# A change to a kernel

A Trainium2 kernel in raw Bass for eight cores. Each change is traced through the code before it is run; then its result is given, and at the end why.

## The inputs

From the reference program:

~~~python
kernel_name = 'mk_macaron_d1_jaxref_1024_1448ea'
def setup_inputs(seed: int = 0):
    np.random.seed(seed)
    _w = jnp.asarray
    def _L0_attn_setup():
        import jax, jax.numpy as jnp
        import numpy as np
        DIM = 1024
        DIM_HEAD = 128
        HEADS = 8
        DIM_INNER = DIM_HEAD * HEADS
        key = jax.random.key(seed)
        k_x, k_qkv, k_out = jax.random.split(key, 3)
        x = jax.random.normal(k_x, (2, 2048, DIM), dtype=jnp.float32)
        gamma = jnp.ones((DIM,), dtype=jnp.float32)
        w_qkv = jax.random.uniform(k_qkv, (DIM_INNER * 3, DIM), dtype=jnp.float32, minval=-1.0, maxval=1.0) / np.sqrt(DIM)
        w_out = jax.random.uniform(k_out, (DIM, DIM_INNER), dtype=jnp.float32, minval=-1.0, maxval=1.0) / np.sqrt(DIM_INNER)
        return {'x': x, 'gamma': gamma, 'w_qkv': w_qkv, 'w_out': w_out}
    _L0_attn_in = _L0_attn_setup()
    def _L0_ffn_setup():
        import jax, jax.numpy as jnp
        import numpy as np
        LORA_DIM = 16
        LORA_TOKEN_INDEX = 1
        B, S, D, H = (4, 2048, 1024, 4096)
        key = jax.random.key(seed)
        ks = jax.random.split(key, 6)
        x = jax.random.normal(ks[0], (B, S, D), dtype=jnp.float32)
        W1 = jax.random.normal(ks[1], (H, D), dtype=jnp.float32) * 0.02
        b1 = jnp.zeros((H,), dtype=jnp.float32)
        W2 = jax.random.normal(ks[2], (D, H), dtype=jnp.float32) * 0.02
        b2 = jnp.zeros((D,), dtype=jnp.float32)
        scale = jnp.asarray(0.001, dtype=jnp.float32)
        return {'x': x, 'W1': W1, 'b1': b1, 'W2': W2, 'b2': b2, 'scale': scale}
    _L0_ffn_in = _L0_ffn_setup()
    _d = {
        "L0_attn_x": _L0_attn_in["x"],
        "L0_attn_gamma": _L0_attn_in["gamma"],
        "L0_attn_w_qkv": _L0_attn_in["w_qkv"],
        "L0_attn_w_out": _L0_attn_in["w_out"],
        "L0_ffn_W1": _L0_ffn_in["W1"],
        "L0_ffn_b1": _L0_ffn_in["b1"],
        "L0_ffn_W2": _L0_ffn_in["W2"],
        "L0_ffn_b2": _L0_ffn_in["b2"],
        "L0_ffn_scale": _L0_ffn_in["scale"],
    }
    _x0 = _d["L0_attn_x"]
    _d["L0_attn_x"] = jax.random.normal(jax.random.fold_in(jax.random.key(seed), 1), (16, 2048, 1024), dtype=_x0.dtype)
    del _x0
    return _d
~~~

## The kernel

This version passes the check below. Parts that the changes do not touch are left out, as marked.

~~~python
import contextlib
import numpy as np
import ml_dtypes
import concourse.bass as bass
import concourse.mybir as mybir
F32 = mybir.dt.float32
BF16 = mybir.dt.bfloat16
AF = mybir.ActivationFunctionType
ALU = mybir.AluOpType
AX = mybir.AxisListType
bfnp = ml_dtypes.bfloat16
DM = 1024
S = 2048
BPC = 2
H = 4096
CC = 8
HC = 32
# ... lines 18 to 24 left out
LN_EPS = 1e-5
QO0, K0, V0 = 0, 5 * S, 8 * S
NSLAB = 24
SLABW = 4096
SM_B1, SM_GAM, SM_B2, SM_SCALE, SM_W = 0, HC, HC + CC, HC + 2 * CC, HC + 2 * CC + 1
# ... lines 30 to 48 stand in the diff
        self.sem, self.step, self.known = sem, step, known
        self.seen, self.n = {}, 0
    def up(self, key):
        self.n += self.step
        self.seen[key] = self.n
        return self.step
    def at(self, key):
        return self.known[key] if self.known is not None else 1
COMPUTE_SIGS = (
# ... lines 58 to 64 stand in the diff
def fresh(st, seq, ti):
    return ti == 0 and not (st == "f1" and seq > 0)
def quads(st, seq, ti):
# ... lines 68 to 77 stand in the diff
    return st == "f1" and seq == 0 and n0 < NT
def applied_by_pool(st, seq, n0, cc):
    return cold(st, seq, n0) and 4 <= cc < 7
# ... lines 81 to 88 left out
def weight_uses():
    out = []
    for seq in range(BPC):
        for st in ("f1", "at", "f2"):
# ... lines 93 to 96 left out
            for ti in range(2):
                for q in range(8):
                    out.append((("w1", st, seq, ti, q), q))
                for oc in range(8):
                    out.append((("w2", st, seq, ti, oc), 8 + oc))
    return out
USES = weight_uses()
USE_NO = {name: n for n, (name, _) in enumerate(USES)}
FEED = [n for n, (name, _) in enumerate(USES) if name[0] != "at"]
# ... lines 106 to 112 stand in the diff
FIRST += [("q", 0, 3), ("k", 0, 3)] + [("v", 0, t) for t in range(12, 16)]
LATER = [("q", 1, 3), ("k", 1, 3)]
LATER += [(kind, h, nb) for kind, h in (("q", 2), ("k", 2), ("q", 3), ("k", 3), ("q", 4), ("k", 4)) for nb in range(4)]
LATER += [("v", 1, t) for t in range(16)]
PART0 = [("p0", qb, oc) for qb in (2, 3) for oc in range(CC)]
for _h in range(5, HEADS):
    LATER += [(kind, _h, nb) for kind in "qk" for nb in range(4)]
# ... lines 120 to 128 stand in the diff
    def __init__(self):
        self.items, self.now, self.due, self.open, self.norm_at = [], 0.0, [], False, 0.0
    def settle(self):
        later, held = [], False
        for t, item in sorted(self.due, key=lambda d: d[0]):
            if t <= self.now and not (self.open and item[0] in ("norm", "bound")) and not (held and item[0] == "sq"):
                self.items.append(item)
            else:
                held = held or item[0] == "norm"
# ... lines 138 to 177 left out
    for ui, (h, qb) in enumerate(UNITS):
# ... lines 179 to 220 left out
def emit(tables):
    nc = bass.Bass("TRN2", target_bir_lowering=False)
    C = host_constants()
# ... lines 224 to 226 left out
    smallh = nc.dram_tensor("smallh", [128, SM_W], F32, kind="ExternalInput").ap()
    evd = nc.dram_tensor("evd", [2, 2, 16, DM], BF16, kind="Internal").ap()
    consts = {k: nc.inline_tensor(v, name=k).ap() for k, v in C.items()}
    with contextlib.ExitStack() as ctx:
        def sb(name, shape, dtype):
            return ctx.enter_context(nc.sbuf_tensor(name, shape, dtype))
        R = sb("R", [128, CC * S], F32)
        arena = sb("arena", [128, HC * NT], BF16)
        xn = sb("xn", [128, CC * S], BF16)
# ... lines 236 to 242 left out
        ev = [sb(f"ev{i}", [128, 512], BF16) for i in range(2)]
# ... lines 244 to 246 left out
        small = sb("small", [128, SM_W], F32)
        b2half = sb("b2half", [128, CC], F32)
        ident = sb("ident", [128, 128], BF16)
        meanb = sb("meanb", [128, 128], BF16)
        onesb = sb("onesb", [128, 128], BF16)
        meanf = sb("meanf", [128, 128], F32)
        partb = sb("partb", [128, 128], BF16)
        tri = sb("tri", [128, 128], BF16)
        cols = sb("cols", [128, 6], F32)
        nrm = sb("nrm", [128, 2], F32)
        nrd = sb("nrd", [128, 8], F32)
        nrx = sb("nrx", [128, 4], F32)
# ... lines 259 to 265 left out
        evt = [pb[:, 1024 * i: 1024 * (i + 1)].bitcast(F32) for i in range(4)]
        ps = [ctx.enter_context(nc.psum_tensor(f"ps{i}", [128, 512], F32)) for i in range(8)]
        p7b = ps[7][:, :].bitcast(BF16)
        g = {}
        for name in COMPUTE_SIGS:
            g[name] = Sig(ctx.enter_context(nc.semaphore(name=name)), 1, tables.get(name))
        for name in DMA_SIGS:
            g[name] = Sig(ctx.enter_context(nc.semaphore(name=name)), 16, tables.get(name))
        def rsl(cc, t0, w=512):
            return R[:, cc * S + t0: cc * S + t0 + w]
        def xsl(st, cc, n0, w=512):
            slot = (n0 // 512) if st == "at" else (n0 // 512) % 2
            c0 = slot * 4096 + cc * 512 + n0 % 512
# ... lines 279 to 281 left out
        def r_ready(e, st, seq, n0, cc):
# ... lines 283 to 290 left out
            else:
                qb = n0 // 512
                if qb < 2:
# ... lines 294 to 299 stand in the diff
        def evicter(kind, h):
            return "proj_evd" if h >= (1 if kind == "v" else 2) else "proj_ev"
# ... lines 302 to 311 left out
        def four_squares(st, seq, n0):
            return n0 < NT and st != "at" and fresh(st, seq, 0)
        def sq_place(st, seq, n0, cc):
            if four_squares(st, seq, n0):
                return xn[:, 4096 + (cc % 4) * 512: 4608 + (cc % 4) * 512]
            return sqt[:, (cc % 2) * 512:(cc % 2 + 1) * 512]
# ... lines 318 to 324 stand in the diff
            return oddc[(2 * seq + (st == "f2")) % 2]
        def released(n):
            name = USES[n][0]
            if name[0] == "w1":
# ... lines 329 to 343 left out
        def tensor_program(pe):
            freed = {}
            def bank_free(b):
                if b in freed:
                    name, key = freed[b]
                    pe.wait_ge(g[name].sem, g[name].at(key))
            def ln_mean(st, seq, n0):
                k = (st, seq, n0)
                src, _, _, b, _ = ln_places(st, n0)
                bank_free(b)
                if pool_sum(st, seq, n0):
                    pe.wait_ge(g["addp"].sem, g["addp"].at((k, 6)))
                else:
                    pe.wait_ge(g["add"].sem, g["add"].at((k, 6)))
                pe.matmul(ps[b][:, :], meanf[:, :], src[:, :], start=True, stop=True).then_inc(
                    g["sum_mm"].sem, g["sum_mm"].up(k))
                freed[b] = ("sub", (k, CC - 1))
            def ln_square(st, seq, n0, cc):
                k = (st, seq, n0)
                b = ln_places(st, n0)[4]
                if cc == 0:
                    bank_free(b)
                pe.wait_ge(g["sq"].sem, g["sq"].at((k, cc)))
                pe.matmul(ps[b][:, :], meanb[:, :], sq_place(st, seq, n0, cc), start=(cc == 0), stop=(cc == CC - 1)).then_inc(g["sq_mm"].sem, g["sq_mm"].up((k, cc)))
                freed[b] = ("var", k)
            def turn_tokens(st, seq):
                pe.wait_ge(g["tok"].sem, g["tok"].at((st, seq)))
                bank_free(7)
                for cc in range(CC):
                    i = pe.transpose(p7b[0:16, cc * 128:(cc + 1) * 128], tk[:, cc * 16:(cc + 1) * 16], ident[:, :])
                i.then_inc(g["tr_mm"].sem, g["tr_mm"].up((st, seq)))
                freed[7] = ("lq_ev", (st, seq))
# ... lines 376 to 384 stand in the diff
                    return
                a, b = norms
                for k, n1 in ((a, 1), (b, 6)):
                    if n in (n1, n1 + 1) and t in (1, 2):
                        c = 4 * (n - n1) + 2 * (t - 1)
                        ln_square(*k, c)
# ... lines 391 to 405 left out
            def ffn(st, seq):
                f = (st, seq)
                for ti in range(2):
                    t0 = ti * NT
                    base = USE_NO[("w1", st, seq, ti, 0)]
                    for n, (q, nh) in enumerate(quads(st, seq, ti)):
# ... lines 412 to 418 stand in the diff
                            for i in range(4):
                                if c0 == 0:
                                    bank_free(i)
                                for cc in range(c0, c1):
                                    if i == 0 and cc % 4 == 0:
                                        pe.wait_ge(g["wbt"].sem, g["wbt"].at((use, cc // 4)))
# ... lines 425 to 429 left out
                                if c1 == CC:
                                    m.then_inc(g["h_mm"].sem, g["h_mm"].up((f, ti, q, nh, i)))
# ... lines 432 to 437 left out
                    for n in range(16):
                        oc, nh = n // 2, n % 2
# ... lines 440 to 443 left out
                        pe.wait_ge(g["gelu"].sem, g["gelu"].at((f, ti, 7, nh, 3)))
                        for k in range(HC):
                            if k % 16 == 0:
                                pe.wait_ge(g["wbt"].sem, g["wbt"].at((use, k // 16)))
                            m = pe.matmul(ps[b][:, :], wt[:, k * 128:(k + 1) * 128], h_act(k // 4 + 8 * (k % 4), nh),
                                          start=(k == 0), stop=(k == HC - 1))
                            if k % 8 == 7:
                                if k == HC - 1:
                                    m.then_inc(g["w2_mm"].sem, g["w2_mm"].up((f, ti, oc, nh)))
                                w2_side(st, seq, ti, n, k // 8)
                        freed[b] = ("w2_ev", (f, ti, oc, nh))
            def start():
# ... lines 456 to 461 stand in the diff
            def attn(seq):
                wo = {}
                def out_projection(qb, oc, b, f0, f1, first, last):
# ... lines 465 to 473 left out
                    if last and f1 == HPH:
                        m.then_inc(g["op_mm"].sem, g["op_mm"].up((seq, "p0", qb, oc)))
                        freed[b] = ("resa", (seq, "p0", qb, oc))
                    elif last:
                        m.then_inc(g["op_mm"].sem, g["op_mm"].up((seq, qb, oc)))
                        freed[b] = ("ope" if tail_on_pool(qb, oc) else "resa", (seq, qb, oc))
                pe.wait_ge(g["late"].sem, g["late"].at("all"))
                turn, scoring, groups = 0, False, 0
                for item in SCHED:
# ... lines 483 to 486 left out
                    if what == "proj":
# ... lines 488 to 495 left out
                            pe.wait_ge(g["xnd"].sem,
                                       g["xnd"].at(("at", seq, (nb // 4 if kind == "v" else nb) * 512, CC - 1)))
                        for cc in range(4 * half, 4 * half + 4):
# ... lines 499 to 501 left out
                            else:
                                c0 = cc * 512 + (h % 4) * 128
# ... lines 504 to 529 left out
                    elif what == "bound":
# ... lines 531 to 533 left out
                        pe.matmul(ps[b][:, 0:8], meanf[:, :], nrd[:, :], start=True, stop=True).then_inc(
# ... lines 535 to 553 left out
                    elif what == "pv":
                        _, h, qb, kt, gi, ui = item
                        w0 = 128 * max(0, kt - 4 * qb)
                        ob, p0 = 3 + ui % 2, (gi % 8) * 512
# ... lines 558 to 566 left out
                    elif what == "sum":
# ... lines 568 to 570 left out
                        for j in range(4):
                            kt = 4 * batch + j
                            w0 = 128 * max(0, kt - 4 * qb)
                            p0 = ((gi - 3 + j) % 8) * 512
# ... lines 575 to 577 left out
                            else:
                                m = pe.matmul(ps[5][32 * j:32 * j + 32, w0:512], onesb[:, 0:32],
                                              pb[:, p0 + w0:p0 + 512], start=(batch == 0), stop=(batch == qb))
                        m.then_inc(g["rs_mm"].sem, g["rs_mm"].up((seq, ui, batch)))
# ... lines 582 to 605 stand in the diff
                ffn("f1", seq)
                attn(seq)
                ffn("f2", seq)
        def scalar_program(act):
            held = {}
# ... lines 611 to 613 left out
            def ln_square(st, seq, n0, cc):
                k = (st, seq, n0)
                r_ready(act, st, seq, n0, cc)
                slot = f"xq{cc % 4}" if four_squares(st, seq, n0) else f"sqt{cc % 2}"
                free(slot)
                act.activation(sq_place(st, seq, n0, cc), rsl(cc, n0), AF.Square).then_inc(g["sq"].sem, g["sq"].up((k, cc)))
                held[slot] = [("sq_mm", (k, cc))]
            def ln_musq(st, seq, n0):
                k = (st, seq, n0)
                _, mus, _, b, _ = ln_places(st, n0)
                if mus is tA:
                    free("tA")
                act.wait_ge(g["sum_mm"].sem, g["sum_mm"].at(k))
                act.activation(mus[:, :], ps[b][:, :], AF.Square).then_inc(g["musq"].sem, g["musq"].up(k))
            def ln_rstd(st, seq, n0):
# ... lines 629 to 633 left out
                act.activation(dev[:, :], mus[:, :], AF.Ln, bias=cols[:, 1:2] if st == "at" else cols[:, 0:1]).then_inc(
# ... lines 635 to 639 left out
            def ln_squares(st, seq, n0, cc0=0, cc1=CC):
                for cc in range(cc0, cc1):
                    ln_square(st, seq, n0, cc)
            def tokens(st, seq):
                lt = lt_place(st, seq)
# ... lines 645 to 648 left out
                act.copy(lt, p7b[0:16, :]).then_inc(g["lt_ev"].sem, g["lt_ev"].up((st, seq)))
                free(f"odd{(2 * seq + (st == 'f2')) % 2}")
                odd = tk[:, :].rearrange("p (c t) -> p c t", c=CC)[:, :, 1:16:2].rearrange("p c i -> p i c")
                act.mul(odd_at(st, seq)[:, :].rearrange("p (i c) -> p i c", c=CC), odd, scol).then_inc(
# ... lines 653 to 655 left out
                act.dma_start(evd[par][0], lt).then_inc(g["evw"].sem, g["evw"].up((st, seq)))
                if not fresh(st, seq, 0):
                    act.wait_ge(g["evw"].sem, g["evw"].at((st, seq)))
                act.copy(sqt[0:16, :].rearrange("t (b s o) -> t b s o", b=2, s=4),
                         p7b[0:16, :].rearrange("t (b o s) -> t b s o", b=2, s=4)).then_inc(
                    g["lq_ev"].sem, g["lq_ev"].up((st, seq)))
                act.wait_ge(g["lq_ev"].sem, g["lq_ev"].at((st, seq)))
# ... lines 663 to 684 stand in the diff
                mean_copy(st, seq, 512)
                ln_rstd(st, seq, 512)
            def mean_copy(st, seq, n0):
                act.copy(evt[n0 // 512][:, :], ps[ln_places(st, n0)[3]][:, :]).then_inc(
                    g["mcopy"].sem, g["mcopy"].up((st, seq, n0)))
            def ffn(st, seq):
                f = (st, seq)
                for ti in range(2):
                    for n, (q, nh) in enumerate(quads(st, seq, ti)):
                        for i in range(4):
                            hc = 4 * q + i
                            act.wait_ge(g["h_mm"].sem, g["h_mm"].at((f, ti, q, nh, i)))
                            act.activation(h_act(hc, nh), ps[i][:, :], AF.Gelu, bias=b1c[:, hc:hc + 1]).then_inc(
                                g["gelu"].sem, g["gelu"].up((f, ti, q, nh, i)))
                    norms = next_norms(st, seq, ti)
                    for n in range(16):
                        oc, nh = n // 2, n % 2
                        act.wait_ge(g["w2_mm"].sem, g["w2_mm"].at((f, ti, oc, nh)))
                        if n == 0 and st == "f2" and ti == 0:
                            act.wait_ge(g["resp"].sem, g["resp"].at((seq, 3, CC - 1)))
                        if n >= 2:
                            act.wait_ge(g["res"].sem, g["res"].at((seq, st, oc - 1, ti * NT + nh * 512)))
                        act.activation(evt[n % 2][:, :], ps[n % 4][:, :], AF.Identity, scale=0.5,
                                       bias=b2half[:, oc:oc + 1]).then_inc(
                            g["w2_ev"].sem, g["w2_ev"].up((f, ti, oc, nh)))
# ... lines 710 to 735 left out
            def attn(seq):
                act.wait_ge(g["res"].sem, g["res"].at((seq, "f1", CC - 1, S - 512)))
                turn, scoring, groups = 0, False, 0
                for item in SCHED:
# ... lines 740 to 744 left out
                    if what == "proj" and item[4] == 1:
# ... lines 746 to 759 left out
                        if groups == 2:
                            ln_musq("at", seq, 1536)
                        if groups == 5:
                            ln_rstd("at", seq, 1536)
                        groups += 1
# ... lines 765 to 770 stand in the diff
                            act.wait_ge(g["rs_mm"].sem, g["rs_mm"].at((seq, ui, qb)))
                        else:
                            act.wait_ge(g["comb"].sem, g["comb"].at((seq, ui)))
                        act.activation(rec[:, :], ps[5][:, :], AF.Ln).then_inc(g["take"].sem, g["take"].up((seq, ui)))
# ... lines 775 to 777 left out
                    elif what == "root":
                        h = item[1]
                        act.wait_ge(g["nprod"].sem, g["nprod"].at((seq, h, 1)))
                        act.activation(nrx[:, 3:4], nrx[:, 2:3], AF.Ln, scale=float(DM * DM), bias=cols[:, 1:2]).then_inc(
                            g["nln"].sem, g["nln"].up((seq, h)))
                        act.wait_ge(g["nln"].sem, g["nln"].at((seq, h)))
                        act.activation(nrx[:, 3:4], nrx[:, 3:4], AF.Exp, scale=0.5).then_inc(
                            g["nsqrt"].sem, g["nsqrt"].up((seq, h)))
                    elif what == "s":
                        _, h, qb, kt, gi, ui = item
                        w0 = 128 * max(0, kt - 4 * qb)
                        p0 = (gi % 8) * 512
# ... lines 790 to 794 left out
                        act.activation(pb[:, p0 + w0:p0 + 512], ps[S_BANK[gi % 3]][:, w0:512], AF.Exp,
                                       bias=negm[:, h:h + 1]).then_inc(g["exp"].sem, g["exp"].up((seq, gi)))
# ... lines 797 to 821 stand in the diff
                    front("f1", 0)
                ffn("f1", seq)
                attn(seq)
                ffn("f2", seq)
        def vector_program(dve):
            held = {}
# ... lines 828 to 830 left out
            def ln_add(st, seq, n0, j):
                k = (st, seq, n0)
                t = ln_places(st, n0)[0]
                if j == 0 and st != "at":
                    r_ready(dve, st, seq, n0, 0)
                if j == 0 or st == "at" or cold(st, seq, n0):
                    r_ready(dve, st, seq, n0, j + 1)
                if j == 0:
                    if t is tB:
                        free("tB")
                        held["tB"] = [("sum_mm", k)]
                    else:
                        free("tC")
                    i = dve.tensor_add(t[:, :], rsl(0, n0), rsl(1, n0))
                else:
                    dve.wait_ge(g["add"].sem, g["add"].at((k, j - 1)))
                    i = dve.tensor_add(t[:, :], t[:, :], rsl(j + 1, n0))
                i.then_inc(g["add"].sem, g["add"].up((k, j)))
# ... lines 849 to 851 left out
            def ln_var(st, seq, n0):
# ... lines 853 to 856 left out
                dve.tensor_sub(mus[:, :], ps[b][:, :], mus[:, :]).then_inc(g["var"].sem, g["var"].up(k))
            def ln_one(st, seq, n0, cc):
                k = (st, seq, n0)
                _, _, dev, b, _ = ln_places(st, n0)
                if cc == 0:
                    dve.wait_ge(g["rstd"].sem, g["rstd"].at(k))
                    free("tB")
                    free("xn")
                t = tB if cc % 2 == 0 else tA
                mine = [c for c in range(cc) if c % 2 == cc % 2 and not applied_by_pool(st, seq, n0, c)]
                if mine:
                    dve.wait_ge(g["xnd"].sem, g["xnd"].at((st, seq, n0, mine[-1])))
                dve.tensor_sub(t[:, :], rsl(cc, n0), ps[b][:, :]).then_inc(g["sub"].sem, g["sub"].up((k, cc)))
                dve.wait_ge(g["sub"].sem, g["sub"].at((k, cc)))
                if st == "at":
                    i = dve.scalar_tensor_tensor(xsl(st, cc, n0), t[:, :], gamc[:, cc:cc + 1], dev[:, :], ALU.mult,
                                                 ALU.mult)
                else:
                    i = dve.tensor_mul(xsl(st, cc, n0), t[:, :], dev[:, :])
                i.then_inc(g["xnd"].sem, g["xnd"].up((st, seq, n0, cc)))
                held["tB"] = [("xnd", (st, seq, n0, CC - 1))]
                if dev is tC:
                    held["tC"] = [("xnd", (st, seq, n0, CC - 1))]
# ... lines 880 to 896 left out
            def make(n, half):
                kind, st, seq, ti, j = USES[n][0]
                if half == 0:
                    if even_on_pe(n):
                        dve.wait_ge(g["even_mm"].sem, g["even_mm"].at(n))
                    else:
                        dve.wait_ge(g[f"ev{n % 2}"].sem, g[f"ev{n % 2}"].at(n))
                    dve.wait_ge(g["odd"].sem, g["odd"].at((st, seq)))
                    if n >= 3:
                        name, key = released(n - 3)
                        dve.wait_ge(g[name].sem, g[name].at(key))
                dve.wait_ge(g[f"fl{half}"].sem, g[f"fl{half}"].at(n))
                odd = odd_at(st, seq)
                i0 = j // 2 + (4 if kind == "w2" else 0)
                for k in range(4):
                    cc = half * 4 + k
                    i = dve.scalar_tensor_tensor(wb[n % 3][:, cc * 512:(cc + 1) * 512], even_place(n)[:, :],
                                                 odd[:, i0 * 8 + cc: i0 * 8 + cc + 1],
                                                 F[half][:, k * 512:(k + 1) * 512], ALU.mult, ALU.add)
                i.then_inc(g["wbt"].sem, g["wbt"].up((n, half)))
            def make_slab(n):
                make(n, 0)
                make(n, 1)
            def w2_side(st, seq, ti, n):
# ... lines 921 to 947 left out
                if ahead < len(USES) and USES[ahead][0][0] != "at":
                    make(ahead, n % 2)
            def ffn(st, seq):
                f = (st, seq)
                for ti in range(2):
                    t0 = ti * NT
                    base = USE_NO[("w1", st, seq, ti, 0)]
                    if fresh(st, seq, ti):
                        if not cold(st, seq, 512):
                            ln_var(st, seq, 512)
                            make_slab(base + 1)
                        else:
                            make(base + 1, 0)
                            ln_one(st, seq, 512, 0)
                            make(base + 1, 1)
                        ln_apply(st, seq, 512, 1 if cold(st, seq, 512) else 0)
# ... lines 964 to 967 left out
                    for n in range(16):
                        oc, nh = n // 2, n % 2
                        n0 = t0 + nh * 512
                        dve.wait_ge(g["w2_ev"].sem, g["w2_ev"].at((f, ti, oc, nh)))
                        dve.tensor_add(rsl(oc, n0), rsl(oc, n0), evt[n % 2][:, :]).then_inc(
                            g["res"].sem, g["res"].up((seq, st, oc, n0)))
                        w2_side(st, seq, ti, n)
            def start():
# ... lines 976 to 981 left out
                ln_one("f1", 0, 0, 2)
                ln_one("f1", 0, 0, 3)
                make(0, 1)
                ln_var("f1", 0, 512)
                ln_one("f1", 0, 0, 7)
# ... lines 987 to 992 stand in the diff
                    ln_one("at", seq, 1024, cc)
                    if cc == 2:
# ... lines 995 to 1000 stand in the diff
                    if what == "s" and not scoring:
                        scoring, turn = True, 0
                    if what in ("op", "p0", "norm", "bound"):
                        rot = (6, 7) if scoring else (0, 1, 2)
                        b = rot[turn % len(rot)]
                    if what == "proj" and item[4] == 1:
# ... lines 1007 to 1009 left out
                        if evicter(kind, h) == "proj_evd":
# ... lines 1011 to 1018 left out
                            else:
                                c0 = kcol(h, nb * 512) if kind == "k" else vcol(h, nb)
# ... lines 1021 to 1028 left out
                    elif what == "sq":
# ... lines 1030 to 1034 left out
                        c0 = qcol(h, nb) if kind == "q" else kcol(h, nb * 512)
                        dve.tensor_mul(nsq[nb], arena[:, c0:c0 + 512], arena[:, c0:c0 + 512]).then_inc(
                            g["nsq"].sem, g["nsq"].up((seq, kind, h, nb)))
                    elif what == "norm":
# ... lines 1039 to 1042 left out
                        dve.reduce_max(nrm[:, w:w + 1], ps[b][:, :], AX.X).then_inc(
                            g["nmax"].sem, g["nmax"].up((seq, kind, h)))
                        dve.wait_ge(g["nmax"].sem, g["nmax"].at((seq, kind, h)))
                        if kind == "q" and held.get("nrd"):
                            dve.wait_ge(g["bnd_mm"].sem, g["bnd_mm"].at(held["nrd"]))
                        dve.tensor_scalar_mul(nrd[:, 4 * w:4 * w + 4], cols[:, 2:6], nrm[:, w:w + 1]).then_inc(
                            g["nmask"].sem, g["nmask"].up((seq, kind, h)))
                        held["nrd"] = (seq, h)
                    elif what == "bound":
# ... lines 1052 to 1054 left out
                        dve.reduce_max(nrx[:, 0:2], ps[b][:, 0:8].rearrange("p (w j) -> p w j", j=4), AX.X).then_inc(
                            g["nprod"].sem, g["nprod"].up((seq, h, 0)))
                        dve.wait_ge(g["nprod"].sem, g["nprod"].at((seq, h, 0)))
                        dve.tensor_mul(nrx[:, 2:3], nrx[:, 0:1], nrx[:, 1:2]).then_inc(
# ... lines 1059 to 1066 left out
                    elif what == "split":
                        _, h, qb, ui = item
                        dve.wait_ge(g["rs_mm"].sem, g["rs_mm"].at((seq, ui, qb)))
                        dve.tensor_copy(hi, ps[5][:, :]).then_inc(g["hi"].sem, g["hi"].up((seq, ui)))
                        dve.wait_ge(g["hi"].sem, g["hi"].at((seq, ui)))
                        dve.tensor_sub(lo, ps[5][:, :], hi).then_inc(g["lo"].sem, g["lo"].up((seq, ui)))
                    elif what == "out":
# ... lines 1074 to 1077 left out
                        dve.wait_ge(g["pv_mm"].sem, g["pv_mm"].at((seq, LAST_G[ui])))
                        dve.tensor_mul(arena[:, o0:o0 + 512], ps[3 + ui % 2][:, :], rec[:, :]).then_inc(
                            g["oaev"].sem, g["oaev"].up((seq, ui)))
# ... lines 1081 to 1097 stand in the diff
                ffn("f1", seq)
                attn(seq)
                ffn("f2", seq)
        def gpsimd_program(pool):
            held = {}
            def attn_load(n):
                sig, key = released(n - 3)
                pool.wait_ge(g[sig].sem, g[sig].at(key))
                ld = g[f"wc{n % 3}"]
                pool.dma_start(wb[n % 3][:, :], wall[USES[n][1]], max_dma_last_dim=4096).then_inc(ld.sem, ld.up(n))
            def ln_add(st, seq, n0, j):
                k = (st, seq, n0)
                t = ln_places(st, n0)[0]
                if cold(st, seq, n0) and j == 0:
                    r_ready(pool, st, seq, n0, 0)
                r_ready(pool, st, seq, n0, j + 1)
                if j == 0:
                    if st == "f2":
                        pool.wait_ge(g["nrm_mm"].sem, g["nrm_mm"].at((seq, "k", HEADS - 1)))
                    i = pool.tensor_add(t[:, :], rsl(0, n0), rsl(1, n0))
                else:
                    pool.wait_ge(g["addp"].sem, g["addp"].at((k, j - 1)))
                    i = pool.tensor_add(t[:, :], t[:, :], rsl(j + 1, n0))
                i.then_inc(g["addp"].sem, g["addp"].up((k, j)))
            def ln_apply(st, seq, n0):
                dev = ln_places(st, n0)[2]
                pool.wait_ge(g["mcopy"].sem, g["mcopy"].at((st, seq, n0)))
                pool.wait_ge(g["rstd"].sem, g["rstd"].at((st, seq, n0)))
                if n0 > 0:
                    pool.wait_ge(g["even_mm"].sem, g["even_mm"].at(1))
                    pool.wait_ge(g["evw"].sem, g["evw"].at((st, seq)))
                for cc in range(CC):
                    if applied_by_pool(st, seq, n0, cc):
                        t = evt[2]
                        if held.get("t"):
                            pool.wait_ge(g["xnp"].sem, g["xnp"].at(held["t"]))
                        pool.tensor_sub(t[:, :], rsl(cc, n0), evt[n0 // 512][:, :]).then_inc(
                            g["subp"].sem, g["subp"].up((st, seq, n0, cc)))
                        pool.wait_ge(g["subp"].sem, g["subp"].at((st, seq, n0, cc)))
                        pool.tensor_mul(xsl(st, cc, n0), t[:, :], dev[:, :]).then_inc(
# ... lines 1138 to 1143 stand in the diff
                ln_apply("f1", 0, 512)
            def attn(seq):
                first = USE_NO[("at", seq, 0, 2)]
                slab_of = {("at", seq, hh, m): n for n, (name, _) in enumerate(USES) for hh in range(2) for m in range(4)
# ... lines 1148 to 1150 left out
                pool.wait_ge(g["late"].sem, g["late"].at("all"))
                for item in SCHED:
# ... lines 1153 to 1159 left out
                    elif what == "s" and item[3] >= 4 * item[2]:
                        _, h, qb, kt, gi, ui = item
                        c0 = (gi % 8) * 512 + 128 * (kt - 4 * qb)
                        pool.wait_ge(g["exp"].sem, g["exp"].at((seq, gi)))
                        pool.tensor_mul(pb[:, c0:c0 + 128], pb[:, c0:c0 + 128], tri[:, :]).then_inc(
                            g["mask"].sem, g["mask"].up((seq, gi)))
# ... lines 1166 to 1178 stand in the diff
                for ti in range(2):
                    if seq + 1 == BPC and ti == 1:
                        continue
                    for oc in range(CC):
                        pool.wait_ge(g["res"].sem, g["res"].at((seq, "f2", oc, ti * NT + 512)))
# ... lines 1184 to 1195 left out
        def sync_program(sp):
# ... lines 1197 to 1203 left out
            def even_load(k, n):
                kind, st, seq, ti, j = USES[n][0]
                par, t, q = (2 * seq + (st == "f2")) % 2, 2 * (j // 2), 0
                sig = g["evw"]
                if kind == "w2":
                    t, q, sig = t + 8, 1, g["evq"]
                sp.wait_ge(sig.sem, sig.at((st, seq)))
                before = [m for m in FEED[:k] if m % 2 == n % 2 and not even_on_pe(m)]
                if before:
                    sp.wait_ge(g["wbt"].sem, g["wbt"].at((before[-1], 1)))
                ld = g[f"ev{n % 2}"]
                sp.dma_start(ev[n % 2][:, :],
                             evd[par][q][t:t + 1, (j % 2) * 512:(j % 2 + 1) * 512].broadcast_to([128, 512])).then_inc(
                    ld.sem, ld.up(n))
            x_block(0)
            for k, n in enumerate(FEED):
# ... lines 1220 to 1244 stand in the diff
                    n0 = NT + nh * 512
                    sp.wait_ge(g["res"].sem, g["res"].at((BPC - 1, "f2", oc, n0)))
                    sp.dma_start(outT[BPC - 1][oc][:, n0:n0 + 512], rsl(oc, n0)).then_inc(last.sem, last.up((oc, nh)))
            sp.wait_ge(last.sem, last.n)
# ... lines 1249 to 1285 left out
    for core in range(x.shape[0] // BPC):
# ... lines 1287 to 1295 left out
    return np.ascontiguousarray(np.concatenate(outs, axis=0))
# ... lines 1297 to 1302 left out
~~~

## The check

Each version is built for the chip and then run in the instruction-level simulator with its race detector on. The run must end, and the outputs must be finite and agree with the reference within bounds. A version can fail by a data race, a semaphore race, a deadlock, NaN or inf, wrong values, a read of memory that it has not written, or a refusal by the build. The simulator fills memory that was never written with NaN and refuses most reads of bytes that still belong to an earlier tile.

## Change 1, to the kernel above

~~~diff
--- before.py
+++ after.py
@@ -30,19 +30,13 @@
 def host_constants():
     c = {}
     c["ident_bf"] = np.eye(128, dtype=bfnp)
-    c["mean_bf"] = np.full((128, 128), 1.0 / DM, bfnp)
-    c["ones_bf"] = np.ones((128, 128), bfnp)
-    c["part_bf"] = np.full((128, 128), 1.0 / 32, bfnp)
-    c["mean_f32"] = np.full((128, 128), 1.0 / DM, np.float32)
     j = np.arange(128)[None, :]
     k = np.arange(128)[:, None]
     c["tri_bf"] = np.where(j >= k, 1.0, 0.0).astype(bfnp)
-    cols = np.zeros((128, 6), np.float32)
-    cols[:, 0] = LN_EPS
-    cols[:, 1] = 1e-30
+    mask = np.zeros((128, 4), np.float32)
     for i in range(4):
-        cols[32 * i, 2 + i] = 1.0
-    c["cols_f32"] = cols
+        mask[32 * i, i] = 1.0
+    c["mask_f32"] = mask
     return c
 class Sig:
     def __init__(self, sem, step, known):
@@ -58,7 +52,7 @@
     "sum_mm", "sq_mm", "tr_mm", "even_mm", "h_mm", "w2_mm", "proj_mm", "nrm_mm", "s_mm", "rs_mm", "pv_mm", "op_mm",
     "sq", "musq", "lnv", "rstd", "lt_ev", "odd", "gelu", "w2_ev", "proj_ev", "proj_evd", "nsq", "bnd_mm", "nmask", "nln", "nsqrt", "exp", "b2h",
     "add", "var", "sub", "xnd", "res", "nmax", "nprod", "nneg", "recip", "hi", "lo", "comb", "take", "oaev", "mask", "tsub", "tok", "lq_ev", "addp", "ope", "resp", "resa", "wbt",
-    "warm", "mcopy", "subp", "xnp",
+    "cst", "warm", "mcopy", "subp", "xnp",
 )
 DMA_SIGS = ("ini", "late", "xp0", "xp1", "xp2", "xp3", "xr0", "xr1", "xr2", "xr3", "evw", "evq", "ev0", "ev1", "xs2", "fl0", "fl1", "wc0", "wc1", "wc2", "last") + tuple(
     f"xl{i}" for i in range(8)) + tuple(f"st{i}" for i in range(8))
@@ -68,10 +62,10 @@
     if fresh(st, seq, ti):
         return [(0, 0), (1, 0), (0, 1), (1, 1)] + [(q, nh) for q in range(2, 8) for nh in range(2)]
     return [(q, nh) for q in range(8) for nh in range(2)]
-def chunk_steps(st, seq, ti, q):
-    if fresh(st, seq, ti) and q == 0:
+def chunk_steps(st, seq, ti, q, nh):
+    if fresh(st, seq, ti) and q == 0 and (st == "f1" or nh == 1):
         return [(0, 1), (1, 2), (2, 3), (3, 4), (4, 5), (5, 6), (6, 8)]
-    if fresh(st, seq, ti) and q == 1:
+    if fresh(st, seq, ti) and q == 1 and nh == 0:
         return [(0, 4), (4, 8)]
     return [(0, 8)]
 def cold(st, seq, n0):
@@ -106,7 +100,11 @@
 AHEAD = 3
 UNITS = [(h, qb) for h in range(HEADS) for qb in range(4)]
 def even_on_pe(n):
-    return n < 2
+    kind, st, seq, ti, j = USES[n][0]
+    return kind == "w1" and fresh(st, seq, ti) and j < 2
+def even_bank(n):
+    kind, st, seq, ti, j = USES[n][0]
+    return ((5, 4) if st == "f1" else (4, 6))[j]
 FIRST = [("v", 0, t) for t in range(8)]
 FIRST += [(kind, h, nb) for kind in "qk" for h in range(2) for nb in range(2)]
 FIRST += [("q", 0, 2), ("k", 0, 2), ("q", 1, 2), ("k", 1, 2)] + [("v", 0, t) for t in range(8, 12)]
@@ -120,9 +118,9 @@
     LATER += [PART0.pop(0) for _ in range((4, 4, 2)[_h - 5])]
 LATER += PART0
 HALVES = [(6, 6, 6, 6)] + [(6, 4, 5, 5)] * 5 + [(6, 5, 5, 2), (3, 3, 8, 8)]
-TAIL = [(qb, oc) for qb in (1, 2, 3) for oc in range(CC)]
+TAIL = [(qb, oc) for oc in range(CC) for qb in (1, 2)] + [(3, oc) for oc in range(CC)]
 def tail_on_pool(qb, oc):
-    return qb >= 2
+    return qb == 2 or (qb == 3 and oc % 2 == 1)
 def gathered(qb):
     return qb >= 2
 class Order:
@@ -294,6 +292,8 @@
                     e.wait_ge(g["resa"].sem, g["resa"].at((seq, qb, cc)))
                 else:
                     e.wait_ge(g["resp"].sem, g["resp"].at((seq, qb, CC - 1)))
+                    if qb == 3:
+                        e.wait_ge(g["resa"].sem, g["resa"].at((seq, 3, CC - 2)))
         def evicted(e, seq, kind, h, nb):
             name = evicter(kind, h)
             e.wait_ge(g[name].sem, g[name].at((seq, kind, h, nb)))
@@ -318,7 +318,7 @@
         def pool_sum(st, seq, n0):
             return (st == "f2" and n0 < NT) or (cold(st, seq, n0) and n0 > 0)
         def even_place(n):
-            return ps[5 - n] if even_on_pe(n) else ev[n % 2]
+            return ps[even_bank(n)] if even_on_pe(n) else ev[n % 2]
         def lt_place(st, seq):
             return xn[0:16, 6144:7168] if fresh(st, seq, 0) else sqt[0:16, :]
         def odd_at(st, seq):
@@ -376,9 +376,10 @@
             def even_row(n):
                 _, st, seq, ti, j = USES[n][0]
                 pe.wait_ge(g["lt_ev"].sem, g["lt_ev"].at((st, seq)))
-                pe.matmul(ps[5 - n][:, :], ident[0:16, 0:1].broadcast_to([16, 128]),
+                bank_free(even_bank(n))
+                pe.matmul(ps[even_bank(n)][:, :], ident[0:16, 0:1].broadcast_to([16, 128]),
                           lt_place(st, seq)[:, j * 512:(j + 1) * 512], start=True, stop=True).then_inc(g["even_mm"].sem, g["even_mm"].up(n))
-                freed[5 - n] = ("wbt", (n, 1))
+                freed[even_bank(n)] = ("wbt", (n, 1))
             def w2_side(st, seq, ti, n, t):
                 norms = next_norms(st, seq, ti)
                 if norms is None:
@@ -412,7 +413,7 @@
                         use = base + q
                         wt = wb[use % 3]
                         n0 = t0 + nh * 512
-                        steps = chunk_steps(st, seq, ti, q)
+                        steps = chunk_steps(st, seq, ti, q, nh)
                         if len(steps) == 1:
                             pe.wait_ge(g["xnd"].sem, g["xnd"].at((st, seq, n0, CC - 1)))
                         for c0, c1 in steps:
@@ -456,6 +457,7 @@
                 for cc in range(CC):
                     ln_square("f1", 0, 0, cc)
                 ln_mean("f1", 0, 0)
+                pe.wait_ge(g["ini"].sem, g["ini"].at("all"))
                 turn_tokens("f1", 0)
                 even_row(0)
                 even_row(1)
@@ -582,24 +584,30 @@
                         freed[5] = ("take", (seq, ui))
                     elif what == "comb":
                         _, h, qb, ui = item
+                        if ui == len(UNITS) - 1:
+                            for cc in range(4):
+                                ln_square("f2", seq, 0, cc)
                         pe.wait_ge(g["hi"].sem, g["hi"].at((seq, ui)))
                         pe.wait_ge(g["lo"].sem, g["lo"].at((seq, ui)))
                         pe.matmul(ps[5][:, :], partb[:, :], hi, start=True, stop=False)
                         pe.matmul(ps[5][:, :], partb[:, :], lo, start=False, stop=True).then_inc(
                             g["comb"].sem, g["comb"].up((seq, ui)))
+                ln_mean("f2", seq, 0)
                 for n, (qb, oc) in enumerate(TAIL):
                     bank_free(n % 4)
                     out_projection(qb, oc, n % 4, 0 if qb == 1 else HPH, HEADS, True, True)
-                    for n0, c0, c1 in {0: ((0, 0, 4),), 2: ((0, 4, 8),), 15: ((512, 0, 4),), 20: ((512, 4, 8),)}.get(n, ()):
-                        for cc in range(c0, c1):
-                            ln_square("f2", seq, n0, cc)
-                    if n == 1:
-                        ln_mean("f2", seq, 0)
-                    if n == 5:
+                    for cc in {1: (4, 5), 2: (6, 7)}.get(n, ()):
+                        ln_square("f2", seq, 0, cc)
+                    for cc in {11: (0, 1), 13: (2, 3), 15: (4, 5), 17: (6,), 19: (7,)}.get(n, ()):
+                        ln_square("f2", seq, 512, cc)
+                    if n == 7:
                         turn_tokens("f2", seq)
-                    if n == 17:
+                    if n == 12:
+                        even_row(USE_NO[("w1", "f2", seq, 0, 0)])
+                    if n == 21:
                         ln_mean("f2", seq, 512)
-            pe.wait_ge(g["ini"].sem, g["ini"].at("all"))
+                        even_row(USE_NO[("w1", "f2", seq, 0, 1)])
+            pe.wait_ge(g["cst"].sem, g["cst"].at("all"))
             for seq in range(BPC):
                 if seq == 0:
                     start()
@@ -663,22 +671,24 @@
                 act.dma_start(evd[par][1], sqt[0:16, :]).then_inc(g["evq"].sem, g["evq"].up((st, seq)))
                 held["sqt0"] = held["sqt1"] = [("evq", (st, seq))]
                 held["lt"] = [("evw", (st, seq))]
-                if cold(st, seq, 0):
-                    held["lt"].append(("even_mm", 1))
+                if fresh(st, seq, 0):
+                    held["lt"].append(("even_mm", USE_NO[("w1", st, seq, 0, 1)]))
                 held[f"odd{par}"] = [("wbt", (USE_NO[("w2", st, seq, 1, 7)], 1))]
             def front(st, seq):
+                act.wait_ge(g["cst"].sem, g["cst"].at("warm"))
+                act.activation(nrx[:, 0:1], nrx[:, 1:2], AF.Ln).then_inc(g["warm"].sem, g["warm"].up(0))
+                ln_squares(st, seq, 0, 0, 4)
                 ini = g["ini"]
-                for dst, src in ((meanb, consts["mean_bf"]), (cols, consts["cols_f32"]), (meanf, consts["mean_f32"]),
-                                 (ident, consts["ident_bf"]), (small, smallh)):
+                for dst, src in ((ident, consts["ident_bf"]), (small, smallh)):
                     act.dma_start(dst[:, :], src).then_inc(ini.sem, ini.up("all"))
-                act.wait_ge(ini.sem, ini.at("all"))
-                act.activation(nrx[:, 0:1], cols[:, 0:1], AF.Ln).then_inc(g["warm"].sem, g["warm"].up(0))
-                act.mul(b2half[:, :], small[:, SM_B2:SM_B2 + CC], 0.5).then_inc(g["b2h"].sem, g["b2h"].up(0))
-                act.wait_ge(g["b2h"].sem, g["b2h"].at(0))
-                ln_squares(st, seq, 0)
+                ln_squares(st, seq, 0, 4, CC)
+                act.wait_ge(g["cst"].sem, g["cst"].at("all"))
                 ln_musq(st, seq, 0)
                 mean_copy(st, seq, 0)
                 ln_rstd(st, seq, 0)
+                act.wait_ge(ini.sem, ini.at("all"))
+                act.mul(b2half[:, :], small[:, SM_B2:SM_B2 + CC], 0.5).then_inc(g["b2h"].sem, g["b2h"].up(0))
+                act.wait_ge(g["b2h"].sem, g["b2h"].at(0))
                 tokens(st, seq)
                 ln_squares(st, seq, 512)
                 ln_musq(st, seq, 512)
@@ -765,6 +775,8 @@
                     elif what == "tail":
                         _, h, qb, ui = item
                         rec = tA if ui % 2 == 0 else tB
+                        if ui == len(UNITS) - 1:
+                            ln_squares("f2", seq, 0, 0, 4)
                         if ui >= 2:
                             act.wait_ge(g["oaev"].sem, g["oaev"].at((seq, ui - 2)))
                         if not gathered(qb):
@@ -797,25 +809,23 @@
                 held["sqt0"] = held["sqt1"] = [("comb", (seq, 31))]
                 held["tA"] = [("oaev", (seq, 31))]
                 held["rstd"] = []
-                ln_squares("f2", seq, 0)
+                ln_squares("f2", seq, 0, 4, CC)
                 ln_musq("f2", seq, 0)
                 ln_rstd("f2", seq, 0)
+                copied = [t for t in TAIL if tail_on_pool(*t)]
                 for n, (qb, oc) in enumerate(TAIL):
-                    if tail_on_pool(qb, oc):
-                        i = n - 8
-                        act.wait_ge(g["op_mm"].sem, g["op_mm"].at((seq, qb, oc)))
-                        if i >= 4:
-                            q4, o4 = [t for t in TAIL if tail_on_pool(*t)][i - 4]
-                            act.wait_ge(g["resp"].sem, g["resp"].at((seq, q4, o4)))
-                        act.copy(evt[i % 4][:, :], ps[n % 4][:, :]).then_inc(g["ope"].sem, g["ope"].up((seq, qb, oc)))
-                    if n == 5:
+                    if not tail_on_pool(qb, oc):
+                        continue
+                    i = copied.index((qb, oc))
+                    act.wait_ge(g["op_mm"].sem, g["op_mm"].at((seq, qb, oc)))
+                    if i >= 4:
+                        act.wait_ge(g["resp"].sem, g["resp"].at((seq,) + copied[i - 4]))
+                    act.copy(evt[i % 4][:, :], ps[n % 4][:, :]).then_inc(g["ope"].sem, g["ope"].up((seq, qb, oc)))
+                    if i == 2:
                         tokens("f2", seq)
-                    if n in (10, 12):
-                        ln_squares("f2", seq, 512, n - 10, n - 8)
-                    if n in (15, 17):
-                        ln_squares("f2", seq, 512, n - 11, n - 9)
-                    if n == 19:
-                        ln_musq("f2", seq, 512)
+                    for cc in {3: (0, 1), 4: (2,), 5: (3, 4), 6: (5,), 7: (6, 7)}.get(i, ()):
+                        ln_square("f2", seq, 512, cc)
+                ln_musq("f2", seq, 512)
                 ln_rstd("f2", seq, 512)
             for seq in range(BPC):
                 if seq == 0:
@@ -987,6 +997,8 @@
             def attn(seq):
                 def residual(key, qb, oc, b):
                     dve.wait_ge(g["op_mm"].sem, g["op_mm"].at(key))
+                    if key == (seq, 3, oc):
+                        dve.wait_ge(g["resa"].sem, g["resa"].at((seq, "p0", 3, oc)))
                     dve.tensor_add(rsl(oc, qb * 512), rsl(oc, qb * 512), ps[b][:, :]).then_inc(
                         g["resa"].sem, g["resa"].up(key))
                 for cc in range(CC):
@@ -995,6 +1007,7 @@
                         ln_var("at", seq, 1536)
                 ln_apply("at", seq, 1536)
                 held["nsq"] = [("xnd", ("at", seq, 1536, CC - 1))]
+                dve.wait_ge(g["late"].sem, g["late"].at("all"))
                 turn, scoring = 0, False
                 for item in SCHED:
                     what = item[0]
@@ -1081,17 +1094,19 @@
                 held["tB"] = [("oaev", (seq, 31))]
                 held["xn"] = [("proj_mm", (seq,) + LAST_PROJ)]
                 slab = USE_NO[("w1", "f2", seq, 0, 0)]
-                for n in range(8):
-                    residual((seq, 1, n), 1, n, n % 4)
-                    if n == 1:
+                for n, (qb, oc) in enumerate(TAIL):
+                    if tail_on_pool(qb, oc):
+                        continue
+                    residual((seq, qb, oc), qb, oc, n % 4)
+                    if (qb, oc) == (1, 1):
                         ln_var("f2", seq, 0)
+                    if (qb, oc) == (1, 2):
                         first_tokens("f2", seq)
-                    if n == 4:
-                        ln_one("f2", seq, 0, 0)
-                        ln_one("f2", seq, 0, 1)
-                for cc in range(2, CC):
-                    ln_one("f2", seq, 0, cc)
-                make_slab(slab)
+                    for cc in {(1, 3): (0, 1), (1, 4): (2,), (1, 5): (3, 4), (1, 6): (5,), (1, 7): (6, 7)}.get((qb, oc), ()):
+                        ln_one("f2", seq, 0, cc)
+                    if (qb, oc) == (3, 2):
+                        make(slab, 0)
+                make(slab, 1)
             for seq in range(BPC):
                 if seq == 0:
                     start()
@@ -1138,6 +1153,14 @@
                             g["xnp"].sem, g["xnp"].up((st, seq, n0, cc)))
                         held["t"] = (st, seq, n0, cc)
             def start():
+                cst = g["cst"]
+                pool.memset(nrx[:, 0:4], 1.0).then_inc(cst.sem, cst.up("warm"))
+                pool.memset(meanb[:, :], 1.0 / DM)
+                pool.memset(meanf[:, :], 1.0 / DM)
+                pool.memset(onesb[:, :], 1.0)
+                pool.memset(partb[:, :], 1.0 / 32)
+                pool.memset(cols[:, 0:1], LN_EPS)
+                pool.memset(cols[:, 1:2], 1e-30).then_inc(cst.sem, cst.up("all"))
                 for j in range(7):
                     ln_add("f1", 0, 512, j)
                 ln_apply("f1", 0, 0)
@@ -1166,13 +1189,13 @@
                     elif what == "op" and item[4] == 0 and item[3] >= 2:
                         ln_add("f2", seq, 0, item[3] - 2)
                 ln_add("f2", seq, 0, 6)
-                for j in range(7):
-                    ln_add("f2", seq, 512, j)
                 for i, (qb, oc) in enumerate([t for t in TAIL if tail_on_pool(*t)]):
                     pool.wait_ge(g["ope"].sem, g["ope"].at((seq, qb, oc)))
                     pool.wait_ge(g["resa"].sem, g["resa"].at((seq, "p0", qb, oc)))
                     pool.tensor_add(rsl(oc, qb * 512), rsl(oc, qb * 512), evt[i % 4][:, :]).then_inc(
                         g["resp"].sem, g["resp"].up((seq, qb, oc)))
+                    if qb == 2 and oc > 0:
+                        ln_add("f2", seq, 512, oc - 1)
             start()
             for seq in range(BPC):
                 attn(seq)
@@ -1220,25 +1243,22 @@
                 name, slab = USES[n]
                 if k == 1:
                     late = g["late"]
-                    for dst, src in ((onesb, consts["ones_bf"]), (partb, consts["part_bf"]), (tri, consts["tri_bf"])):
-                        sp.dma_start(dst[:, :], src).then_inc(late.sem, late.up("all"))
+                    for dst, src in ((tri[:, :], consts["tri_bf"]), (cols[:, 2:6], consts["mask_f32"])):
+                        sp.dma_start(dst, src).then_inc(late.sem, late.up("all"))
                 if 2 <= k < 2 + CC:
                     s = g["xs2"]
                     sp.dma_start(rsl(k - 2, NT, NT), xT[0][k - 2][:, NT:S]).then_inc(s.sem, s.up(k - 2))
-                early = name[:2] == ("w1", "f2") and name[3:] == (0, 0)
-                if not even_on_pe(n) and not early:
+                if not even_on_pe(n):
                     even_load(k, n)
                 for half in range(2):
                     if k > 0:
                         sp.wait_ge(g["wbt"].sem, g["wbt"].at((FEED[k - 1], half)))
-                    if early:
+                    if name[:2] == ("w1", "f2") and name[3:] == (0, 0):
                         sp.wait_ge(g["proj_mm"].sem, g["proj_mm"].at((name[2],) + LAST_PROJ))
                     ld = g[f"fl{half}"]
                     sp.dma_start(F[half][:, :], wall[slab][:, half * 2048:(half + 1) * 2048]).then_inc(ld.sem, ld.up(n))
                     if k == 0 and half == 0:
                         x_block(1)
-                if early:
-                    even_load(k, n)
             last = g["last"]
             for oc in range(CC):
                 for nh in range(2):
~~~

### Trace

1. Hunks, in order.
- Constants: mean, ones and part arrays are dropped; `mask_f32` [128,4] replaces `cols_f32`.
- Signals: `cst` is added.
- `chunk_steps` takes `nh`.
- `even_on_pe` now covers f2 slabs j<2; `even_bank` gives f1 (5,4), f2 (4,6).
- `TAIL` interleaves qb 1 and 2, then qb 3; `tail_on_pool` takes qb 2 and odd oc of qb 3.
- `r_ready` gains a `resa` wait for qb 3.
- `even_place` and `even_row` use `even_bank`, with `bank_free`.
- PE: `ini` wait moves after `ln_mean`, squares of f2/0 move before the last comb, and the tail is re-timed.
- Act: `held["lt"]`, `front` and tail are reordered.
- DVE: a `late` wait and a new tail.
- Pool: memsets of meanb, meanf, onesb, partb, cols 0:2 and nrx, and the 512 adds are interleaved.
- SP: two `late` DMAs; `early` ordering is removed.

2. Constants: does each reader have a writer before it? Pool raises `cst` to 1 after nrx and to 2 after `cols[:, 1:2]`. The intermediate memsets precede the last one on Pool. Each Q7 core goes through its share in order and completion needs all eight, so value 2 covers them. PE waits `cst.at("all")` before any matmul. Act waits it before `ln_musq` and `ln_rstd`, and its first squares use no constant. The values 1/1024, 1/32 and 1 are exact in bf16. `cols[:, 2:6]` comes by DMA under `late`; DVE now waits `late` before SCHED. The two `late` DMAs are waited for only by their total. Closed.

3. `ident` and `small`: PE waits `ini` before `turn_tokens`; Act waits it before `b2half` and `tokens`. DVE's later `gamc` use follows `odd`, which Act raises after the `ini` wait. The body of DVE's first-token code is left out.

4. `chunk_steps`: f1 q=1 nh=1 becomes one step that waits only `xnd` of cc 7, while cc 4..6 come from Pool. `quads` gives (0,0),(1,0),(0,1),(1,1), so (0,1) has already gone chunk by chunk through n0=512 on PE. The chunk waits themselves are left out, but they also served (0,1) before. For f2 every `xnd` is DVE's and rises in order.

5. `even_on_pe` unpacks five fields, while "at" names have four. Its callers `even_load`, `make` and FEED see only w1/w2 names. Legal.

6. Moved squares: f2/0 has `four_squares` true (`fresh("f2",..)` and n0<NT), so they go to `xn[:, 4096:6144]`, not `sqt`. Is xn still read by projections? Act has executed "root" of head 7, whose `nprod` follows a PE product issued after head 7's projections, so by unit 31 it is ordered. PE's wait for sq 0..3 ahead of comb 31 needs `resa` (seq,0,0..3). Whether every qb 0 op item precedes that comb is in SCHED lines left out, as is the square bank of `ln_places`.

7. Tail by hand. n=0 is (1,0) bank 0, n=1 is (2,0) bank 1, n=15 is (2,7) bank 3, n=16..23 is (3,0..7). Copied is (2,0..7),(3,1),(3,3),(3,5),(3,7), i=0..11.
- PE n=2 issues squares 6,7. DVE's var follows residual (1,1), op n=2; Act's rstd follows.
- PE n=5 needs ope(2,0), which Act issues after rstd.
- PE n=7 turns tokens; `tok` follows residual (1,2), op n=4. Act's `tokens` at i=2 needs op n=5 and then tr_mm at n=7, which needs ope(2,1), i=1.
- Act i=3 makes squares 0,1 of 512 for PE n=11; i=5 makes 3,4, and square 4 frees on sq_mm 0 at n=11; i=7 makes 6,7 for n=17,19.
- PE n=21 takes the 512 sum, whose last add follows (2,7).
No cycle appears in these waits.

8. Banks of the even rows: even 0 at n=12 frees bank 4, even 1 at n=21 frees bank 6. A cycle would arise if the f2/0 mean sat in bank 4 (sub 7 follows residual n=14), or if the 512 square sat in bank 6. `ln_places` is left out, so neither can be asserted. DVE's `make(slab, 0)` after (3,2), op n=18, finds even_mm of n=12.

9. `resa` and `resp`: on R block 3, even oc is added by DVE and odd oc by Pool. `r_ready` waits resp(3,7) and resa(3,6), the last of each. Pool's add j=oc-1 of 512 waits resa(1,oc), and residual (1,0) is earlier on DVE. Evt slots are reused after `copied[i - 4]`. Clean.

10. `lt_place` for f2 is `xn[0:16, 6144:7168]`. Its readers are now three: the DMA `act.dma_start(evd[par][0], lt)` signalling `evw`, and even_row 0 and 1. Who overwrites it? `xsl("f2", cc, 512)` is slot 1, c0 = 4096+cc*512: cc 4 gives 6144:6656, cc 5 gives 6656:7168. DVE writes these in `ln_apply` of ffn f2. Both matmul readers are covered, since `make_slab(base + 1)` waits even_mm(base+1).

11. What covers the DMA read? Act's wait for `evw` right after that DMA stands under `if not fresh(st, seq, 0)`, false here. Formerly `make(slab)` waited ev of slab base, and SP issued that load after `sp.wait_ge(sig.sem, ...)` on evw, so DVE inherited the order. Now slabs base and base+1 have `even_on_pe` true, and `even_load` is skipped for both. The first SP wait on evw for f2 comes at base+2, after the fl loads of base+1 have been issued. DVE's waits before the write include odd, even_mm, fl0/fl1 of base and base+1, var inputs, rstd, and `xn` held on LAST_PROJ. odd and lt_ev come from Act instructions that do not wait for the DMA.

12. Could Act's rstd(512) carry it? After the DMA Act waits lq_ev and issues the evq DMA. The following copies, squares (xq slots) and musq print no evw wait. Even a completed evq would not show that evw completed: the Trainium skill's DMA page says DMAs through the same engine are not ordered apart from their completion semaphores. For the cold case Pool prints both waits, `even_mm` and `evw`, before the same columns. For f2 no counterpart is printed. DVE's `ln_apply` body is left out; nothing in the diff adds one.

13. Weighing. The missing edge from the evw DMA's read of xn 6144:7168 to DVE's cc 4 and 5 writes of f2/512 is present on every schedule, in both sequences, unless an unseen line holds it. The bank cycles of step 8 are only possible. The forecast is a data race between Act's token-row DMA and the f2 normalisation.

Verdict before the run: it fails with a data race (chance of passing: 35 in 100).

### Result

The version failed with a data race.

~~~text
RaceCondition: Single-core race (core 0)
WRITE(xn) without proper synchronization with prior op READ(xn) that updates evw to 32, but this WRITE only waited on evw >= 16. The prior op is SDMA packets on HWDGE queue of Activation (qActDynamicHW) engines 0,1,2,3,4,5,6,7,8,9,10,11,12,13,14,15 (#4 on engine 0).
Prior Instruction I-18581 : ACT DMACopy out=[dt.bfloat16@evd_set+32768:[[1024, 16], [1, 1024]]] in=[dt.bfloat16@xn_set+6144:[[16384, 16], [1, 1024]]] queue=qActDynamicHW mode=Copy oob_is_err=True cce_op=AluOpType.bypass single_packet=False ant_dge_precooked=True  update:S[evw]+=16
Current Instruction I-23243 : DVE TensorTensor out=[dt.bfloat16@xn_set+6144:[[16384, 128], [1, 512]]] in=[dt.float32@tB_set:[[512, 128], [1, 512]], dt.float32@tC_set:[[512, 128], [1, 512]]] op=AluOpType.mult  update:S[xnd]++1
~~~

## Trying a fix

Steps 10 to 13 of the trace found this: Act's evw DMA (I-18581, evw to 32) reads xn from 6144, DVE's cc 4 multiply (I-23243) overwrites it, and only evw >= 16 is inherited. A repair needs DVE to wait for evw of f2 before that write.

~~~diff
--- before.py
+++ after.py
@@ -873,4 +873,6 @@
                     free("tB")
                     free("xn")
+                if st == "f2" and n0 == 512 and cc == 4:
+                    dve.wait_ge(g["evw"].sem, g["evw"].at((st, seq)))
                 t = tB if cc % 2 == 0 else tA
                 mine = [c for c in range(cc) if c % 2 == cc % 2 and not applied_by_pool(st, seq, n0, c)]
~~~

The full count for the token rows now precedes DVE's cc 4 and 5 writes, in both sequences. Act issues that DMA before its rstd for 512, so the wait closes no cycle. The next evw increment belongs to a later stage that depends on this normalisation, so no semaphore race should arise. The risk left is a second race in the re-timed tail, hidden so far; a pass is more likely than not. Chance of passing: 80 in 100.

The patched version passed the check.

The run confirms that full `evw` for f2 ahead of the cc 4 write removes the reported race, and that no deadlock or hidden race follows; the patched version was not run on a chip. The patch cures the fault: cc 0 to 3 write columns 4096:6144, which that DMA does not read, so they need no such wait, and only cc 4 and what follows on DVE may be held by it. A wait on Act before `ln_rstd("f2", seq, 512)` would also reach DVE, through `rstd`.

## Why change 1 failed

An engine that overwrites the source of a DMA needs something that shows that the DMA has read it, such as the full completion count, waited for directly or inherited. The Trainium skill's DMA page says that an intermediate count does not tell which bytes have landed. Before the change, the ev load that `make(slab)` waited for carried that order to DVE. A chip has no other edge either, so overwritten token rows could reach `evd`. The DMA is issued well before the write, so a bad run may be rare; not run.

The trace in hindsight. The forecast was right. Step 11 decided it, after step 10 had placed the columns of cc 4. Step 8 (banks in `ln_places`) and step 6 (SCHED order, square bank) rested on left-out lines. The patched version keeps those lines and runs through, so neither gives a deadlock there. Steps 12 and 13 left `ln_apply`'s unseen body open; the message shows that no f2 `evw` wait reached the write. Step 12 was too strict about `evq`. Within one ring a later packet's write comes after an earlier packet's read, so where both DMAs are spread over the same engines in the same way, a full `evq` would show that the token rows had been read. The forecast does not change, since no wait for that `evq` count is printed ahead of the write either.

To carry over. When a change removes a load or its wait, list every order that other engines inherited through it, and check each asynchronous DMA read of a reused buffer for a completion wait that reaches the next engine that writes there, directly or through other waits.
